# A change to a kernel

A Trainium2 kernel in raw Bass. Each change is traced through the code before it is run; then its result is given, and at the end why.

## The inputs

From the reference program:

~~~python
kernel_name = 'mk_xattn_ffn_d1_seqx_r8_822f3d'
~~~

The reference program's inputs, by name, type and shape:

~~~text
x: float32 [16, 128, 256]
ctx_2048: float32 [16, 128, 256]
L0_xattn_ssm_kernel: float32 [16, 256]
L0_xattn_D: float32 [16]
L0_ffn_w_gate: float32 [256, 8]
L0_ffn_W1: float32 [8, 256, 128]
L0_ffn_b1: float32 [8, 128]
L0_ffn_W2: float32 [8, 128, 256]
L0_ffn_b2: float32 [8, 256]
~~~

## The kernel

This version passes the check below.

~~~python
from contextlib import ExitStack
import concourse.bass as bass
from concourse import mybir
B, HD, L = 16, 128, 256
H, DH = 16, 8
E, I = 8, 128
P = 128
GB = 4
G = B // GB
NC = L // P
CB = NC * GB
TOK = GB * P
ND = DH // 2 + 1
NPAIR = ND * DH
W = DH + ND - 1
HS = 2
STEPS = H // HS
HALF = H // 2
RING = 4
ZW = 72
EPS = 1e-5
EULER = 2.718281828459045
def block_kernel(nc, x, k_src, toep_src, d_src, wgate, w1, b1t, w2, b2, out):
    F32 = mybir.dt.float32
    F32R = mybir.dt.float32r
    ALU = mybir.AluOpType
    ACT = mybir.ActivationFunctionType
    AX = mybir.AxisListType.X
    ctx = ExitStack()
    with ctx:
        def sb(name, shape, dt=F32):
            return ctx.enter_context(nc.sbuf_tensor(name, shape, dt))
        def pb(name):
            return ctx.enter_context(nc.psum_tensor(name, [P, 512], F32))
        def sem(name):
            return ctx.enter_context(nc.semaphore(name))
        toep = sb("toep", [P, H, L])
        w1h = sb("w1h", [P, NC, E, I], F32R)
        w1l = sb("w1l", [P, NC, E, I], F32R)
        w2h = sb("w2h", [P, E, L], F32R)
        w2l = sb("w2l", [P, E, L], F32R)
        wg_sb = sb("wg_sb", [P, NC, E])
        wgh = sb("wgh", [P, NC, E], F32R)
        wgl = sb("wgl", [P, NC, E], F32R)
        b1_sb = sb("b1_sb", [P, E])
        b2_sb = sb("b2_sb", [2 * E, L])
        b2h = sb("b2h", [2 * E, L], F32R)
        b2l = sb("b2l", [2 * E, L], F32R)
        d_sb = sb("d_sb", [P, H])
        ident = sb("ident", [P, P])
        ones = sb("ones", [P, P])
        rank_sb = sb("rank_sb", [P, GB, E])
        half = sb("half", [P, GB])
        euler = sb("euler", [P, GB])
        pick = sb("pick", [2 * E, E, P])
        pickr = sb("pickr", [2 * E, E, P], F32R)
        x_sb = sb("x_sb", [P, B, L])
        xn = sb("xn", [P, GB, L])
        kx = sb("kx", [P, H, NC, GB, W])
        qx = sb("qx", [P, H, NC, GB, W])
        kv = sb("kv", [P, RING, HS, CB * NPAIR])
        z = sb("z", [P, RING, HS, CB, ZW])
        o_sb = sb("o_sb", [P, CB, HD])
        st1 = sb("st1", [P, GB, 6])
        mo1 = sb("mo1", [P, 7, GB])
        rs1 = sb("rs1", [P, GB])
        sh1 = sb("sh1", [P, GB])
        st2 = sb("st2", [P, GB, 6])
        mo2 = sb("mo2", [P, 7, GB])
        rs2 = sb("rs2", [P, GB])
        sh2 = sb("sh2", [P, GB])
        xn2 = sb("xn2", [P, GB, L])
        xh = sb("xh", [P, NC, TOK], F32R)
        xl = sb("xl", [P, NC, TOK], F32R)
        lT = sb("lT", [E, TOK])
        lmax = sb("lmax", [P, GB])
        lsub = sb("lsub", [P, GB, E])
        lexp = sb("lexp", [P, GB, E])
        lsum = sb("lsum", [P, GB])
        lrec = sb("lrec", [P, GB])
        rest = sb("rest", [P, GB, E])
        second = sb("second", [P, GB])
        exp2 = sb("exp2", [P, GB])
        raw2 = sb("raw2", [P, GB])
        eq = sb("eq", [P, GB, E])
        eqr = sb("eqr", [P, GB, E])
        first = sb("first", [P, GB])
        tdif = sb("tdif", [P, GB])
        texp = sb("texp", [P, GB])
        tden = sb("tden", [P, GB])
        tw = sb("tw", [P, GB, 2])
        oh1 = sb("oh1", [P, GB, E])
        oh2 = sb("oh2", [P, GB, E])
        oh1w = sb("oh1w", [P, GB, E])
        oh2w = sb("oh2w", [P, GB, E])
        comb = sb("comb", [P, GB, E])
        combh = sb("combh", [P, GB, E], F32R)
        comb2 = sb("comb2", [P, GB, 2 * E])
        cT = sb("cT", [2 * E, TOK], F32R)
        hg = sb("hg", [P, RING, TOK])
        hw = sb("hw", [P, RING, TOK])
        hh = sb("hh", [P, E, TOK], F32R)
        hl = sb("hl", [P, E, TOK], F32R)
        diag = hg[:].rearrange("p r (q l) -> p (r q) l", l=P)
        w1_raw = hw[:].rearrange("p r (e i) -> p (r e) i", i=I).rearrange("p (c e) i -> p c e i", c=NC)
        w2_raw = hg[:].rearrange("p r (e l) -> p (r e) l", l=L)
        y_ps = [pb(f"y_ps{i}") for i in range(2)]
        m1_ps = [pb(f"m1_ps{i}") for i in range(2)]
        ob_ps = [pb(f"ob_ps{i}") for i in range(2)]
        tr_ps = [pb(f"tr_ps{i}") for i in range(2)]
        down_ps = m1_ps + ob_ps
        last_ps = y_ps + tr_ps
        x0_in = sem("x0_in")
        x_in = sem("x_in")
        kx_in = [sem(f"kx_in{i}") for i in range(2)]
        toep_in = [sem(f"toep_in{i}") for i in range(4)]
        d_in = sem("d_in")
        w_in = sem("w_in")
        stored = sem("stored")
        fill_ok = sem("fill_ok")
        consts = sem("consts")
        diag_ok = sem("diag_ok")
        toep_ok = sem("toep_ok")
        high_ok = sem("high_ok")
        low_ok = sem("low_ok")
        pick_ok = sem("pick_ok")
        moments1 = sem("moments1")
        rstd1 = sem("rstd1")
        shift1 = sem("shift1")
        xn_ok = sem("xn_ok")
        xnT_ps = sem("xnT_ps")
        qx_ok = [sem(f"qx_ok{i}") for i in range(2)]
        kv_ok = sem("kv_ok")
        y_ok = sem("y_ok")
        z_ok = sem("z_ok")
        fold1 = sem("fold1")
        fold2 = sem("fold2")
        fold3 = sem("fold3")
        o_ok = sem("o_ok")
        oT_ps = sem("oT_ps")
        x2_ok = sem("x2_ok")
        moments2 = sem("moments2")
        rstd2 = sem("rstd2")
        shift2 = sem("shift2")
        xn2_ok = sem("xn2_ok")
        x2T_ps = sem("x2T_ps")
        xh_ok = sem("xh_ok")
        xl_ok = sem("xl_ok")
        lT_ps = sem("lT_ps")
        lT_ok = sem("lT_ok")
        logit_ps = sem("logit_ps")
        route = sem("route")
        lexp_ok = sem("lexp_ok")
        exp2_ok = sem("exp2_ok")
        texp_ok = sem("texp_ok")
        cT_ps = sem("cT_ps")
        cT_ok = sem("cT_ok")
        m1_ok = sem("m1_ok")
        gelu_ok = sem("gelu_ok")
        cb_ok = sem("cb_ok")
        hw_ok = sem("hw_ok")
        hh_ok = sem("hh_ok")
        hl_ok = sem("hl_ok")
        hl2_ok = sem("hl2_ok")
        m2_ok = sem("m2_ok")
        out_ok = sem("out_ok")
        MOMENTS = 5
        PARTS = 4
        LOW_POOL = 5
        ROUTE_MAX, ROUTE_SECOND, ROUTE_PAIR = 2, 8, 16
        ROUTE = 25
        def after(eng, s, value):
            if not isinstance(value, int) or value > 0:
                eng.wait_ge(s, value)
        def batches(g, first, n):
            return bass.ds(g * GB + first, n)
        toep_rows = H // len(toep_in)
        block = ctx.enter_context(nc.Block())
        @block.sync
        def _(sp):
            def load_k(g, i):
                hs = slice(i * HALF, (i + 1) * HALF)
                src = k_src[bass.ds(g, 1), :, hs].rearrange("g p h n -> p (g h) n")
                sp.dma_start(kx[:, hs].rearrange("p h c b w -> p h (c b w)"), src).then_inc(kx_in[i], 16)
            def next_k(g):
                for i in range(2):
                    sp.wait_ge(kv_ok, g * STEPS + (i + 1) * (STEPS // 2))
                    load_k(g + 1, i)
            def store(n):
                for t in range(GB):
                    sp.wait_ge(out_ok, n * GB + t + 1)
                    sp.dma_start(out[batches(n, t, 1)].rearrange("b p l -> p b l"),
                                 x_sb[:, batches(n, t, 1), :]).then_inc(stored, 16)
            sp.dma_start(d_sb[:], d_src).then_inc(d_in, 16)
            sp.dma_start(x_sb[:, 0:GB, :], x[0:GB].rearrange("b p l -> p b l")).then_inc(x0_in, 16)
            load_k(0, 0)
            for i, s in enumerate(toep_in):
                h0 = i * toep_rows
                sp.dma_start(toep[:, h0:h0 + toep_rows, :], toep_src[:, h0:h0 + toep_rows, :]).then_inc(s, 16)
                if i == 0:
                    load_k(0, 1)
            sp.dma_start(x_sb[:, GB:B, :], x[GB:B].rearrange("b p l -> p b l")).then_inc(x_in, 16)
            for c in range(NC):
                sp.dma_start(w1_raw[:, c], w1[:, c * P:(c + 1) * P].rearrange("e p i -> p e i")).then_inc(w_in, 16)
            sp.wait_ge(toep_ok, len(toep_in))
            sp.dma_start(w2_raw[:], w2.rearrange("e i l -> i e l")).then_inc(w_in, 16)
            sp.dma_start(wg_sb[:], wgate.rearrange("(c p) e -> p c e", p=P)).then_inc(w_in, 16)
            sp.dma_start(b1_sb[:], b1t).then_inc(w_in, 16)
            sp.dma_start(b2_sb[0:E, :], b2).then_inc(w_in, 16)
            sp.dma_start(b2_sb[E:2 * E, :], b2).then_inc(w_in, 16)
            next_k(0)
            with nc.sync.Fori(1, G - 1) as g:
                next_k(g)
                store(g - 1)
            store(G - 2)
            store(G - 1)
            sp.wait_ge(stored, 16 * B)
        WEIGHTS = 7 * 16
        @block.tensor
        def _(pe):
            def product(o, parts, start, stop):
                (ah, al), (bh, bl) = parts
                nc.tensor.matmul(o, ah, bh, start=start, stop=False)
                nc.tensor.matmul(o, ah, bl, start=False, stop=False)
                return nc.tensor.matmul(o, al, bh, start=False, stop=stop)
            def inputs_T(n):
                after(pe, lT_ok, n - 1)
                after(pe, cT_ok, n - 1)
                pe.wait_ge(xn_ok, (n + 1) * GB)
                for c in range(NC):
                    for b in range(GB):
                        t = nc.tensor.transpose(tr_ps[c][:, b * P:(b + 1) * P],
                                                xn[:, b, c * P:(c + 1) * P], ident[:])
                    t.then_inc(xnT_ps, 1)
            def convolve(g, s, first=False):
                pe.wait_ge(kv_ok, g * STEPS + s + 1)
                for hh in range(HS):
                    h = s * HS + hh
                    if first and h % toep_rows == 0:
                        pe.wait_ge(toep_ok, h // toep_rows + 1)
                    after(pe, z_ok, g * H + h - 1)
                    yp, k = y_ps[h % 2], kv[:, s % RING, hh, :]
                    n = GB * NPAIR
                    nc.tensor.matmul(yp[:, 0:2 * n], toep[:, h, 0:P], k, start=True, stop=False)
                    nc.tensor.matmul(yp[:, n:2 * n], toep[:, h, P:2 * P], k[:, 0:n],
                                     start=False, stop=True).then_inc(y_ok, 1)
            def up(n, e):
                if e >= 2:
                    pe.wait_ge(gelu_ok, n * E + e - 1)
                else:
                    after(pe, out_ok, (n - 1) * GB + e + 1)
                for c in range(NC):
                    t = product(m1_ps[e % 2][:], ((w1h[:, c, e, :], w1l[:, c, e, :]), (xh[:, c, :], xl[:, c, :])),
                                c == 0, c == NC - 1)
                t.then_inc(m1_ok, 1)
            def combine_T(n):
                pe.wait_ge(route, (n + 1) * ROUTE)
                for t in range(GB):
                    last = nc.tensor.transpose(tr_ps[1][0:2 * E, t * P:(t + 1) * P], comb2[:, t, :], ident[:])
                last.then_inc(cT_ps, 1)
            def spread(n, e):
                if e == 0:
                    pe.wait_ge(cT_ok, n + 1)
                if e >= 2:
                    pe.wait_ge(hw_ok, n * E + e - 1)
                else:
                    after(pe, out_ok, n * GB + e - 1)
                nc.tensor.matmul(ob_ps[e % 2][:], pickr[:, e, :], cT[:], start=True, stop=True).then_inc(cb_ok, 1)
            def outputs(n, t, experts, last=False):
                if experts[0] == 0:
                    if last:
                        if t == 0:
                            pe.wait_ge(z_ok, (n + 1) * H)
                    elif t < 2:
                        pe.wait_ge(gelu_ok, n * E + 7 + t)
                    else:
                        pe.wait_ge(hw_ok, n * E + 5 + t)
                o = (last_ps if last else down_ps)[t][:, 0:L]
                tok = slice(t * P, (t + 1) * P)
                for e in experts:
                    if t == 0 and e < LOW_POOL:
                        pe.wait_ge(hl_ok, n * LOW_POOL + e + 1)
                    elif t == 0:
                        pe.wait_ge(hl2_ok, n * (E - LOW_POOL) + e - LOW_POOL + 1)
                    product(o, ((hh[:, e, tok], hl[:, e, tok]), (w2h[:, e, :], w2l[:, e, :])), e == 0, False)
                if experts[-1] == E - 1:
                    nc.tensor.matmul(o, cT[:, tok], b2h[:], start=False, stop=False)
                    nc.tensor.matmul(o, cT[:, tok], b2l[:], start=False, stop=True).then_inc(m2_ok, 1)
            def down(n, experts, last=False):
                for t in range(GB):
                    outputs(n, t, experts, last)
            def attention_T(g, nxt):
                pe.wait_ge(o_ok, (g + 1) * STEPS)
                for p in range(2):
                    if p == 0 and nxt:
                        pe.wait_ge(qx_ok[1], (g + 2) * NC)
                    for bb in range(2):
                        for c in range(NC):
                            t = nc.tensor.transpose(tr_ps[p][:, bb * L + c * P:bb * L + (c + 1) * P],
                                                    o_sb[:, c * GB + 2 * p + bb, :], ident[:])
                    t.then_inc(oT_ps, 1)
            def normed_T(g):
                pe.wait_ge(xn2_ok, (g + 1) * GB)
                for c in range(NC):
                    for b in range(GB):
                        t = nc.tensor.transpose(tr_ps[c][:, b * P:(b + 1) * P],
                                                xn2[:, b, c * P:(c + 1) * P], ident[:])
                    t.then_inc(x2T_ps, 1)
            def logits_T(g):
                pe.wait_ge(xl_ok, (g + 1) * NC)
                for c in range(NC):
                    m = product(tr_ps[0][0:E, :], ((wgh[:, c, :], wgl[:, c, :]), (xh[:, c, :], xl[:, c, :])),
                                c == 0, c == NC - 1)
                m.then_inc(lT_ps, 1)
            def logits(g):
                pe.wait_ge(lT_ok, g + 1)
                for t in range(GB):
                    m = nc.tensor.matmul(tr_ps[1][:, t * E:(t + 1) * E], lT[:, t * P:(t + 1) * P], ident[0:E, 0:E],
                                         start=True, stop=True)
                m.then_inc(logit_ps, 1)
            def iteration(t, prev, tail, nxt):
                n = t - 1
                if prev:
                    up(n, 3)
                    spread(n, 2)
                if tail:
                    convolve(t, 6, not prev)
                if prev:
                    up(n, 4)
                    spread(n, 3)
                    up(n, 5)
                if tail:
                    convolve(t, 7, not prev)
                if prev:
                    spread(n, 4)
                    up(n, 6)
                    spread(n, 5)
                    up(n, 7)
                if tail and nxt:
                    inputs_T(t + 1)
                if nxt:
                    convolve(t + 1, 0, not tail)
                    if not tail:
                        inputs_T(t + 1)
                if tail:
                    attention_T(t, nxt)
                if prev:
                    spread(n, 6)
                    spread(n, 7)
                if nxt:
                    convolve(t + 1, 1, not tail)
                if prev:
                    down(n, range(LOW_POOL))
                if tail:
                    normed_T(t)
                if prev:
                    outputs(n, 0, range(LOW_POOL, E))
                    outputs(n, 1, range(LOW_POOL, E))
                if tail:
                    if not prev:
                        pe.wait_ge(high_ok, PARTS)
                        pe.wait_ge(low_ok, 1)
                    logits_T(t)
                if nxt:
                    convolve(t + 1, 2, not tail)
                if prev:
                    outputs(n, 2, range(LOW_POOL, E))
                if tail:
                    logits(t)
                if prev:
                    outputs(n, 3, range(LOW_POOL, E))
                if nxt:
                    convolve(t + 1, 3, not tail)
                if tail:
                    if not prev:
                        pe.wait_ge(low_ok, PARTS)
                        pe.wait_ge(pick_ok, 1)
                    up(t, 0)
                    up(t, 1)
                    combine_T(t)
                    up(t, 2)
                    spread(t, 0)
                if nxt:
                    convolve(t + 1, 4, not tail)
                if tail:
                    spread(t, 1)
                if nxt:
                    convolve(t + 1, 5, not tail)
            def last_group(n):
                up(n, 3)
                spread(n, 2)
                for e in range(4, E):
                    up(n, e)
                    spread(n, e - 1)
                    down(n, range(e - 4, e - 3), True)
                spread(n, E - 1)
                down(n, range(E - 4, E), True)
            pe.wait_ge(consts, 1)
            iteration(-1, False, False, True)
            iteration(0, False, True, True)
            with nc.tensor.Fori(1, G - 1) as t:
                iteration(t, True, True, True)
            iteration(G - 1, True, True, False)
            last_group(G - 1)
        @block.scalar
        def _(act):
            def inputs(n, i):
                after(act, z_ok, (n - 1) * H + (i + 1) * HALF)
                hs = slice(i * HALF, (i + 1) * HALF)
                for c in range(NC):
                    act.wait_ge(xnT_ps, n * NC + c + 1)
                    src = tr_ps[c][:].rearrange("p (b h i) -> p b h i", b=GB, h=H)[:, :, hs, :]
                    d = qx[:, hs, c, :, :].rearrange("p h b w -> p b h w")
                    nc.scalar.copy(d[:, :, :, 0:DH], src)
                    nc.scalar.copy(d[:, :, :, DH:W], src[:, :, :, 0:W - DH]).then_inc(qx_ok[i], 1)
            def norm(g, dst, rs, sh, shift, done):
                act.wait_ge(shift, g + 1)
                for b in range(GB):
                    nc.scalar.activation(dst[:, b, :], x_sb[:, batches(g, b, 1), :].rearrange("p b l -> p (b l)"),
                                         ACT.Identity, bias=sh[:, b:b + 1], scale=rs[:, b:b + 1]).then_inc(done, 1)
            def norm1(n):
                after(act, xnT_ps, n * NC)
                norm(n, xn, rs1, sh1, shift1, xn_ok)
            def normed(g):
                after(act, x2T_ps, g * NC)
                norm(g, xn2, rs2, sh2, shift2, xn2_ok)
                after(act, m1_ok, g * E)
                for c in range(NC):
                    act.wait_ge(x2T_ps, g * NC + c + 1)
                    nc.scalar.copy(xh[:, c, :], tr_ps[c][:]).then_inc(xh_ok, 1)
                act.wait_ge(lT_ps, g + 1)
                nc.scalar.copy(lT[:], tr_ps[0][0:E, :]).then_inc(lT_ok, 1)
            def gelu(n, e):
                act.wait_ge(m1_ok, n * E + e + 1)
                if e >= RING:
                    act.wait_ge(hw_ok, n * E + e - RING + 1)
                nc.scalar.activation(hg[:, e % RING, :], m1_ps[e % 2][:], ACT.Gelu,
                                     bias=b1_sb[:, e:e + 1], scale=1.0).then_inc(gelu_ok, 1)
            def high(n, e):
                act.wait_ge(hw_ok, n * E + e + 1)
                nc.scalar.copy(hh[:, e, :], hw[:, e % RING, :]).then_inc(hh_ok, 1)
            def combine(n):
                act.wait_ge(cT_ps, n + 1)
                nc.scalar.copy(cT[:], tr_ps[1][0:2 * E, :]).then_inc(cT_ok, 1)
            def router(n):
                act.wait_ge(route, n * ROUTE + 2)
                nc.scalar.activation(lexp[:], lsub[:], ACT.Exp).then_inc(lexp_ok, 1)
            def iteration(t, prev, tail, nxt):
                n = t - 1
                if prev:
                    gelu(n, 4)
                    gelu(n, 5)
                    high(n, 2)
                if nxt:
                    norm1(t + 1)
                if prev:
                    high(n, 3)
                if nxt:
                    inputs(t + 1, 0)
                if prev:
                    gelu(n, 6)
                    gelu(n, 7)
                if nxt:
                    inputs(t + 1, 1)
                if prev:
                    for e in range(4, E):
                        high(n, e)
                if tail:
                    normed(t)
                    router(t)
                    if not prev:
                        act.wait_ge(low_ok, PARTS)
                    gelu(t, 0)
                    gelu(t, 1)
                    combine(t)
                    gelu(t, 2)
                    high(t, 0)
                    gelu(t, 3)
                    high(t, 1)
            norm1(0)
            inputs(0, 0)
            inputs(0, 1)
            act.wait_ge(w_in, WEIGHTS)
            for dst, src in ((wgh, wg_sb[:]), (w1h, w1_raw), (w2h, w2_raw), (b2h, b2_sb[:])):
                nc.scalar.copy(dst[:], src).then_inc(high_ok, 1)
            iteration(0, False, True, True)
            with nc.scalar.Fori(1, G - 1) as t:
                iteration(t, True, True, True)
            iteration(G - 1, True, True, False)
            for e in range(4, E):
                gelu(G - 1, e)
                high(G - 1, e - 2)
            high(G - 1, E - 2)
            high(G - 1, E - 1)
        @block.vector
        def _(dve):
            def norm(g, st, mo, moments):
                k = [0]
                def step(ins):
                    k[0] += 1
                    ins.then_inc(moments, 1)
                    if k[0] < MOMENTS:
                        dve.wait_ge(moments, g * MOMENTS + k[0])
                for b in range(GB):
                    last = nc.vector.bn_stats(st[:, b, :], x_sb[:, batches(g, b, 1), :].rearrange("p b l -> p (b l)"))
                step(last)
                nc.vector.tensor_tensor(mo[:, 0], st[:, :, 1], st[:, :, 4], ALU.add)
                nc.vector.tensor_tensor(mo[:, 1], st[:, :, 1], st[:, :, 4], ALU.subtract)
                step(nc.vector.tensor_tensor(mo[:, 2], st[:, :, 2], st[:, :, 5], ALU.add))
                nc.vector.tensor_scalar(mo[:, 3], mo[:, 0], -0.5, None, ALU.mult)
                step(nc.vector.scalar_tensor_tensor(mo[:, 4], mo[:, 1], L / 4, mo[:, 1], ALU.mult, ALU.mult))
                step(nc.vector.tensor_tensor(mo[:, 5], mo[:, 4], mo[:, 2], ALU.add))
                step(nc.vector.tensor_scalar(mo[:, 6], mo[:, 5], 1 / L, EPS, ALU.mult, ALU.add))
                assert k[0] == MOMENTS
            def norm1(n):
                norm(n, st1, mo1, moments1)
            def norm2(g):
                norm(g, st2, mo2, moments2)
            def times_q(g, h):
                s, hh_ = h // HS, h % HS
                if h % HALF == 0:
                    dve.wait_ge(qx_ok[h // HALF], (g + 1) * NC)
                if hh_ == 0:
                    after(dve, o_ok, g * STEPS + s - RING + 1)
                dve.wait_ge(y_ok, g * H + h + 1)
                yv = y_ps[h % 2][:, 0:CB * NPAIR].rearrange("p (c d i) -> p c d i", c=CB, d=ND)
                q = qx[:, h, :, :, :].rearrange("p c b w -> p (c b) w")
                q_far = bass.AP(tensor=q.tensor, offset=q.offset, ap=[*q.ap[:2], [1, ND], [1, DH]])
                rows = z[:, s % RING, hh_, :, :]
                nc.vector.tensor_tensor(rows[:, :, 0:NPAIR].rearrange("p c (d i) -> p c d i", d=ND),
                                        yv, q_far, ALU.mult)
                q_near = bass.AP(tensor=q.tensor, offset=q.offset, ap=[*q.ap[:2], [0, ND - 2], [1, DH]])
                lo = NPAIR + 1
                mirror = rows[:, :, lo:lo + (ND - 2) * (DH + 1)].rearrange(
                    "p c (d i) -> p c d i", d=ND - 2)[:, :, :, 0:DH]
                nc.vector.tensor_tensor(mirror, yv[:, :, 1:ND - 1, :], q_near, ALU.mult).then_inc(z_ok, 1)
            def fold(g, s, k):
                if k == 0:
                    dve.wait_ge(z_ok, g * H + (s + 1) * HS)
                else:
                    dve.wait_ge(fold1, g * STEPS + s + 1)
                n = 32 >> k
                zz = z[:, s % RING].rearrange("p h c w -> p (h c) w")
                nc.vector.tensor_tensor(zz[:, :, 0:n], zz[:, :, 0:n], zz[:, :, n:2 * n],
                                        ALU.add).then_inc((fold1, fold2)[k], 1)
            def attend(g, s):
                for k in range(HS):
                    times_q(g, s * HS + k)
                    if s:
                        fold(g, s - 1, k)
            def attend_rest(g):
                for k in range(2):
                    fold(g, STEPS - 1, k)
            def residual(g):
                for p in range(2):
                    dve.wait_ge(oT_ps, g * 2 + p + 1)
                    xs = x_sb[:, batches(g, 2 * p, 2), :]
                    nc.vector.tensor_tensor(xs, xs, tr_ps[p][:].rearrange("p (b l) -> p b l", b=2),
                                            ALU.add).then_inc(x2_ok, 1)
            def stepper(n, done):
                k = [done]
                def step(ins, wait=True):
                    k[0] += 1
                    ins.then_inc(route, 1)
                    if wait:
                        dve.wait_ge(route, n * ROUTE + k[0])
                    return k[0]
                return step
            def wide(ap):
                return bass.AP(tensor=ap.tensor, offset=ap.offset, ap=[*ap.ap[:2], [0, E]])
            def router_max(n):
                step = stepper(n, 0)
                lg = tr_ps[1][:, 0:GB * E].rearrange("p (t e) -> p t e", t=GB)
                dve.wait_ge(logit_ps, n + 1)
                step(nc.vector.reduce_max(lmax[:], lg, AX))
                done = step(nc.vector.tensor_tensor(lsub[:], lg, wide(lmax[:]), ALU.subtract), wait=False)
                assert done == ROUTE_MAX
            def router_top(n):
                step = stepper(n, ROUTE_MAX)
                def first_of(found, oh):
                    step(nc.vector.tensor_tensor(eqr[:], found, rank_sb[:], ALU.mult))
                    step(nc.vector.reduce_max(first[:], eqr[:], AX))
                    step(nc.vector.tensor_tensor(oh, rank_sb[:], wide(first[:]), ALU.is_equal))
                dve.wait_ge(route, n * ROUTE + ROUTE_MAX)
                step(nc.vector.tensor_scalar(eq[:], lsub[:], 0.0, None, ALU.is_equal))
                first_of(eq[:], oh1[:])
                step(nc.vector.scalar_tensor_tensor(rest[:], oh1[:], -3e38, lsub[:], ALU.mult, ALU.add))
                done = step(nc.vector.reduce_max(second[:], rest[:], AX))
                assert done == ROUTE_SECOND
                step(nc.vector.tensor_tensor(eq[:], rest[:], wide(second[:]), ALU.is_equal))
                first_of(eq[:], oh2[:])
                dve.wait_ge(lexp_ok, n + 1)
                step(nc.vector.reduce_sum(lsum[:], lexp[:], AX))
                step(nc.vector.reciprocal(lrec[:], lsum[:]))
                dve.wait_ge(exp2_ok, n + 1)
                step(nc.vector.tensor_tensor(raw2[:], exp2[:], lrec[:], ALU.mult))
                done = step(nc.vector.tensor_tensor(tdif[:], raw2[:], lrec[:], ALU.subtract), wait=False)
                assert done == ROUTE_PAIR
            def router_combine(n):
                step = stepper(n, ROUTE_PAIR)
                dve.wait_ge(texp_ok, n + 1)
                step(nc.vector.tensor_scalar(tden[:], texp[:], 1.0, None, ALU.add))
                step(nc.vector.reciprocal(tw[:, :, 0], tden[:]))
                step(nc.vector.tensor_tensor(tw[:, :, 1], texp[:], tw[:, :, 0], ALU.mult))
                step(nc.vector.tensor_tensor(oh1w[:], oh1[:], wide(tw[:, :, 0]), ALU.mult), wait=False)
                step(nc.vector.tensor_tensor(oh2w[:], oh2[:], wide(tw[:, :, 1]), ALU.mult))
                step(nc.vector.tensor_tensor(comb[:], oh1w[:], oh2w[:], ALU.add))
                step(nc.vector.tensor_copy(combh[:], comb[:]))
                step(nc.vector.tensor_copy(comb2[:, :, 0:E], combh[:].bitcast(F32)), wait=False)
                done = step(nc.vector.tensor_tensor(comb2[:, :, E:2 * E], comb[:], combh[:].bitcast(F32),
                                                    ALU.subtract), wait=False)
                assert done == ROUTE
            def weigh(n, e):
                dve.wait_ge(gelu_ok, n * E + e + 1)
                dve.wait_ge(cb_ok, n * E + e + 1)
                if e >= RING:
                    dve.wait_ge(hh_ok, n * E + e - RING + 1)
                    dve.wait_ge(hl_ok, n * LOW_POOL + e - RING + 1)
                nc.vector.tensor_tensor(hw[:, e % RING, :], hg[:, e % RING, :], ob_ps[e % 2][:],
                                        ALU.mult).then_inc(hw_ok, 1)
            def low(n, e):
                dve.wait_ge(hh_ok, n * E + e + 1)
                nc.vector.tensor_tensor(hl[:, e, :], hw[:, e % RING, :], hh[:, e, :].bitcast(F32),
                                        ALU.subtract).then_inc(hl2_ok, 1)
            def weight_low(i):
                part, full, high = ((wgl, wg_sb[:], wgh), (w1l, w1_raw, w1h), (w2l, w2_raw, w2h),
                                    (b2l, b2_sb[:], b2h))[i]
                dve.wait_ge(high_ok, i + 1)
                nc.vector.tensor_tensor(part[:], full, high[:].bitcast(F32), ALU.subtract).then_inc(low_ok, 1)
            def lows(g):
                for c in range(NC):
                    dve.wait_ge(xh_ok, g * NC + c + 1)
                    nc.vector.tensor_tensor(xl[:, c, :], tr_ps[c][:], xh[:, c, :].bitcast(F32),
                                            ALU.subtract).then_inc(xl_ok, 1)
            def finish(n, t, last=False):
                dve.wait_ge(m2_ok, n * GB + t + 1)
                xs = x_sb[:, batches(n, t, 1), :].rearrange("p b l -> p (b l)")
                nc.vector.tensor_tensor(xs, xs, (last_ps if last else down_ps)[t][:, 0:L], ALU.add).then_inc(out_ok, 1)
            def iteration(t, prev, tail, nxt):
                n = t - 1
                if tail:
                    if nxt:
                        norm1(t + 1)
                    attend(t, 6)
                if prev:
                    weigh(n, 2)
                    weigh(n, 3)
                if tail:
                    attend(t, 7)
                    attend_rest(t)
                if prev:
                    weigh(n, 4)
                    weigh(n, 5)
                if nxt:
                    attend(t + 1, 0)
                if tail:
                    residual(t)
                    dve.wait_ge(x2_ok, (t + 1) * 2)
                if prev:
                    weigh(n, 6)
                if tail:
                    norm2(t)
                if prev:
                    weigh(n, 7)
                if nxt:
                    attend(t + 1, 1)
                if prev:
                    for e in range(LOW_POOL, E):
                        low(n, e)
                elif tail:
                    weight_low(0)
                    weight_low(1)
                if tail:
                    lows(t)
                    if not prev:
                        weight_low(2)
                        weight_low(3)
                if nxt:
                    attend(t + 1, 2)
                if prev:
                    finish(n, 0)
                if tail:
                    router_max(t)
                    router_top(t)
                if prev:
                    finish(n, 1)
                    finish(n, 2)
                if tail:
                    router_combine(t)
                if prev:
                    finish(n, 3)
                if nxt:
                    attend(t + 1, 3)
                if tail:
                    weigh(t, 0)
                if nxt:
                    attend(t + 1, 4)
                if tail:
                    weigh(t, 1)
                if nxt:
                    attend(t + 1, 5)
            nc.vector.memset(z[:, :, :, :, NPAIR:ZW], 0.0)
            dve.wait_ge(x0_in, 16)
            norm1(0)
            for i, s in enumerate(toep_in):
                dve.wait_ge(diag_ok, i + 1)
                dve.wait_ge(s, 16)
                hs = slice(i * toep_rows, (i + 1) * toep_rows)
                nc.vector.tensor_tensor(toep[:, hs, 0:P], toep[:, hs, 0:P], diag[:, hs], ALU.add).then_inc(toep_ok, 1)
            iteration(-1, False, False, True)
            dve.wait_ge(consts, 2)
            nc.vector.tensor_copy(pickr[:], pick[:]).then_inc(pick_ok, 1)
            dve.wait_ge(x_in, 16)
            iteration(0, False, True, True)
            with nc.vector.Fori(1, G - 1) as t:
                iteration(t, True, True, True)
            iteration(G - 1, True, True, False)
            for e in range(2, E):
                weigh(G - 1, e)
            for e in range(LOW_POOL, E):
                low(G - 1, e)
            for t in range(GB):
                finish(G - 1, t, True)
        @block.gpsimd
        def _(pool):
            def rstd(g, mo, rs, sh, moments, rstd_, shift):
                pool.wait_ge(moments, (g + 1) * MOMENTS)
                nc.gpsimd.tensor_tensor(rs[:], mo[:, 6], half[:], ALU.pow).then_inc(rstd_, 1)
                pool.wait_ge(rstd_, g + 1)
                nc.gpsimd.tensor_tensor(sh[:], mo[:, 3], rs[:], ALU.mult).then_inc(shift, 1)
            def rstd_1(n):
                rstd(n, mo1, rs1, sh1, moments1, rstd1, shift1)
            def rstd_2(g):
                rstd(g, mo2, rs2, sh2, moments2, rstd2, shift2)
            def pairs(g, s):
                if s % (STEPS // 2) == 0:
                    pool.wait_ge(kx_in[s * HS // HALF], (g + 1) * 16)
                after(pool, y_ok, g * H + (s - RING + 1) * HS)
                k = kx[:, s * HS:(s + 1) * HS].rearrange("p h c b w -> p (h c b) w")
                near = bass.AP(tensor=k.tensor, offset=k.offset, ap=[*k.ap[:2], [0, ND], [1, DH]])
                far = bass.AP(tensor=k.tensor, offset=k.offset, ap=[*k.ap[:2], [1, ND], [1, DH]])
                dst = kv[:, s % RING].rearrange("p h (c d i) -> p (h c) d i", d=ND, i=DH)
                nc.gpsimd.tensor_tensor(dst, near, far, ALU.mult).then_inc(kv_ok, 1)
            def folds(g, s):
                zz = z[:, s % RING].rearrange("p h c w -> p (h c) w")
                n = g * STEPS + s + 1
                pool.wait_ge(fold2, n)
                nc.gpsimd.tensor_tensor(zz[:, :, 0:8], zz[:, :, 0:8], zz[:, :, 8:16], ALU.add).then_inc(fold3, 1)
                pool.wait_ge(fold3, n)
                if s == 0:
                    after(pool, oT_ps, g * 2)
                dst = o_sb[:, :, s * HS * DH:(s + 1) * HS * DH].rearrange("p c (h j) -> p h c j", h=HS)
                zh = z[:, s % RING]
                nc.gpsimd.tensor_tensor(dst, zh[:, :, :, 0:8], zh[:, :, :, 64:72], ALU.add).then_inc(o_ok, 1)
            def low(n, e):
                pool.wait_ge(hh_ok, n * E + e + 1)
                nc.gpsimd.tensor_tensor(hl[:, e, :], hw[:, e % RING, :], hh[:, e, :].bitcast(F32),
                                        ALU.subtract).then_inc(hl_ok, 1)
            def second_exp(n):
                pool.wait_ge(route, n * ROUTE + ROUTE_SECOND)
                nc.gpsimd.tensor_tensor(exp2[:], euler[:], second[:], ALU.pow).then_inc(exp2_ok, 1)
            def pair_exp(n):
                pool.wait_ge(route, n * ROUTE + ROUTE_PAIR)
                nc.gpsimd.tensor_tensor(texp[:], euler[:], tdif[:], ALU.pow).then_inc(texp_ok, 1)
            def iteration(t, prev, tail, nxt):
                n = t - 1
                if tail and nxt:
                    rstd_1(t + 1)
                    pairs(t + 1, 0)
                if prev:
                    low(n, 0)
                    low(n, 1)
                if tail:
                    folds(t, 5)
                if prev:
                    low(n, 2)
                if tail:
                    folds(t, 6)
                    folds(t, 7)
                    if nxt:
                        pairs(t + 1, 1)
                if prev:
                    low(n, 3)
                    low(n, 4)
                if nxt:
                    pairs(t + 1, 2)
                if tail:
                    rstd_2(t)
                if nxt:
                    pairs(t + 1, 3)
                    folds(t + 1, 0)
                    pairs(t + 1, 4)
                    folds(t + 1, 1)
                if tail:
                    second_exp(t)
                    pair_exp(t)
                if nxt:
                    pairs(t + 1, 5)
                    folds(t + 1, 2)
                    pairs(t + 1, 6)
                    folds(t + 1, 3)
                    pairs(t + 1, 7)
                    folds(t + 1, 4)
            nc.gpsimd.memset(half[:], -0.5)
            nc.gpsimd.memset(euler[:], EULER)
            nc.gpsimd.memset(ones[:], 1.0).then_inc(fill_ok, 1)
            pool.wait_ge(fill_ok, 1)
            nc.gpsimd.affine_select(ident[:], ones[:], [[-1, P]], compare_op=ALU.is_equal, fill=0.0,
                                    base=0, channel_multiplier=1).then_inc(consts, 1)
            pool.wait_ge(d_in, 16)
            for i in range(len(toep_in)):
                d_wide = bass.AP(tensor=d_sb, offset=i * toep_rows, ap=[[H, P], [1, toep_rows], [0, P]])
                nc.gpsimd.affine_select(diag[:, i * toep_rows:(i + 1) * toep_rows], d_wide, [[0, toep_rows], [-1, P]],
                                        compare_op=ALU.is_equal, fill=0.0, base=0,
                                        channel_multiplier=1).then_inc(diag_ok, 1)
            pairs(0, 0)
            rstd_1(0)
            pairs(0, 1)
            nc.gpsimd.iota(rank_sb[:], [[0, GB], [-1, E]], base=E, channel_multiplier=0,
                           allow_small_or_imprecise_dtypes=True)
            nc.gpsimd.memset(pick[:], 0.0).then_inc(fill_ok, 1)
            for r in range(2):
                pool.wait_ge(fill_ok, 2 + r)
                nc.gpsimd.affine_select(pick[:], pick[:], [[-1, E], [0, P]], compare_op=ALU.not_equal, fill=1.0,
                                        base=-r * E, channel_multiplier=1).then_inc((fill_ok, consts)[r], 1)
            iteration(-1, False, False, True)
            iteration(0, False, True, True)
            with nc.gpsimd.Fori(1, G - 1) as t:
                iteration(t, True, True, True)
            iteration(G - 1, True, True, False)
            iteration(G, True, False, False)
def kernel(x, ctx_2048, L0_xattn_ssm_kernel, L0_xattn_D, L0_ffn_w_gate, L0_ffn_W1, L0_ffn_b1, L0_ffn_W2, L0_ffn_b2):
    import numpy as np
    import concourse.bacc as bacc
    from concourse.bass_utils import run_bass_kernel_spmd as run
    nc = bacc.Bacc("TRN2", target_bir_lowering=False, num_devices=1)
    ssm = np.asarray(L0_xattn_ssm_kernel)
    k = np.asarray(ctx_2048).reshape(G, GB, H, DH, NC, P).transpose(0, 5, 2, 4, 1, 3)
    ahead = np.concatenate([np.zeros((H, P), ssm.dtype), ssm], axis=1)
    arrays = {
        "x": np.asarray(x),
        "k": np.concatenate([k, k[..., :W - DH]], axis=-1).reshape(G, P, H, CB * W),
        "ssm": np.stack([ahead[:, P - m:P - m + L] for m in range(P)]),
        "d": np.broadcast_to(np.asarray(L0_xattn_D)[None, :], (P, H)),
        "w_gate": np.asarray(L0_ffn_w_gate),
        "w1": np.asarray(L0_ffn_W1),
        "b1t": np.asarray(L0_ffn_b1).T,
        "w2": np.asarray(L0_ffn_W2),
        "b2": np.asarray(L0_ffn_b2),
    }
    arrays = {name: np.ascontiguousarray(a) for name, a in arrays.items()}
    args = [nc.dram_tensor(name, a.shape, mybir.dt.from_np(a.dtype), kind="ExternalInput").ap()
            for name, a in arrays.items()]
    out = nc.dram_tensor("out", (B, HD, L), mybir.dt.float32, kind="ExternalOutput").ap()
    block_kernel(nc, *args, out)
    r = run(nc, [arrays], core_ids=[0])
    return r.results[0]["out"]
~~~

## The check

Each version is built for the chip and then run in the instruction-level simulator with its race detector on. The run must end, and the outputs must be finite and agree with the reference within bounds. A version can fail by a data race, a semaphore race, a deadlock, NaN or inf, wrong values, a read of memory that it has not written, or a refusal by the build. The simulator fills memory that was never written with NaN and refuses most reads of bytes that still belong to an earlier tile.

## Change 1, to the kernel above

~~~diff
--- before.py
+++ after.py
@@ -111,6 +111,7 @@
         down_ps = m1_ps + ob_ps
         last_ps = y_ps + tr_ps
         x0_in = sem("x0_in")
+        x1_in = sem("x1_in")
         x_in = sem("x_in")
         kx_in = [sem(f"kx_in{i}") for i in range(2)]
         toep_in = [sem(f"toep_in{i}") for i in range(4)]
@@ -123,6 +124,7 @@
         toep_ok = sem("toep_ok")
         high_ok = sem("high_ok")
         low_ok = sem("low_ok")
+        w1l_ok = sem("w1l_ok")
         pick_ok = sem("pick_ok")
         moments1 = sem("moments1")
         rstd1 = sem("rstd1")
@@ -191,15 +193,17 @@
                     sp.wait_ge(out_ok, n * GB + t + 1)
                     sp.dma_start(out[batches(n, t, 1)].rearrange("b p l -> p b l"),
                                  x_sb[:, batches(n, t, 1), :]).then_inc(stored, 16)
+            sp.dma_start(x_sb[:, 0:GB, :], x[0:GB].rearrange("b p l -> p b l")).then_inc(x0_in, 16)
             sp.dma_start(d_sb[:], d_src).then_inc(d_in, 16)
-            sp.dma_start(x_sb[:, 0:GB, :], x[0:GB].rearrange("b p l -> p b l")).then_inc(x0_in, 16)
             load_k(0, 0)
             for i, s in enumerate(toep_in):
                 h0 = i * toep_rows
                 sp.dma_start(toep[:, h0:h0 + toep_rows, :], toep_src[:, h0:h0 + toep_rows, :]).then_inc(s, 16)
                 if i == 0:
                     load_k(0, 1)
-            sp.dma_start(x_sb[:, GB:B, :], x[GB:B].rearrange("b p l -> p b l")).then_inc(x_in, 16)
+                if i == 1:
+                    sp.dma_start(x_sb[:, GB:2 * GB, :], x[GB:2 * GB].rearrange("b p l -> p b l")).then_inc(x1_in, 16)
+            sp.dma_start(x_sb[:, 2 * GB:B, :], x[2 * GB:B].rearrange("b p l -> p b l")).then_inc(x_in, 16)
             for c in range(NC):
                 sp.dma_start(w1_raw[:, c], w1[:, c * P:(c + 1) * P].rearrange("e p i -> p e i")).then_inc(w_in, 16)
             sp.wait_ge(toep_ok, len(toep_in))
@@ -226,12 +230,13 @@
             def inputs_T(n):
                 after(pe, lT_ok, n - 1)
                 after(pe, cT_ok, n - 1)
-                pe.wait_ge(xn_ok, (n + 1) * GB)
-                for c in range(NC):
-                    for b in range(GB):
+                for b in range(GB):
+                    pe.wait_ge(xn_ok, n * GB + b + 1)
+                    for c in range(NC):
                         t = nc.tensor.transpose(tr_ps[c][:, b * P:(b + 1) * P],
                                                 xn[:, b, c * P:(c + 1) * P], ident[:])
-                    t.then_inc(xnT_ps, 1)
+                        if b == GB - 1:
+                            t.then_inc(xnT_ps, 1)
             def convolve(g, s, first=False):
                 pe.wait_ge(kv_ok, g * STEPS + s + 1)
                 for hh in range(HS):
@@ -300,12 +305,13 @@
                                                     o_sb[:, c * GB + 2 * p + bb, :], ident[:])
                     t.then_inc(oT_ps, 1)
             def normed_T(g):
-                pe.wait_ge(xn2_ok, (g + 1) * GB)
-                for c in range(NC):
-                    for b in range(GB):
+                for b in range(GB):
+                    pe.wait_ge(xn2_ok, g * GB + b + 1)
+                    for c in range(NC):
                         t = nc.tensor.transpose(tr_ps[c][:, b * P:(b + 1) * P],
                                                 xn2[:, b, c * P:(c + 1) * P], ident[:])
-                    t.then_inc(x2T_ps, 1)
+                        if b == GB - 1:
+                            t.then_inc(x2T_ps, 1)
             def logits_T(g):
                 pe.wait_ge(xl_ok, (g + 1) * NC)
                 for c in range(NC):
@@ -361,11 +367,13 @@
                         pe.wait_ge(high_ok, PARTS)
                         pe.wait_ge(low_ok, 1)
                     logits_T(t)
+                    if not prev:
+                        logits(t)
                 if nxt:
                     convolve(t + 1, 2, not tail)
                 if prev:
                     outputs(n, 2, range(LOW_POOL, E))
-                if tail:
+                if tail and prev:
                     logits(t)
                 if prev:
                     outputs(n, 3, range(LOW_POOL, E))
@@ -373,7 +381,8 @@
                     convolve(t + 1, 3, not tail)
                 if tail:
                     if not prev:
-                        pe.wait_ge(low_ok, PARTS)
+                        pe.wait_ge(low_ok, PARTS - 1)
+                        pe.wait_ge(w1l_ok, 1)
                         pe.wait_ge(pick_ok, 1)
                     up(t, 0)
                     up(t, 1)
@@ -451,9 +460,8 @@
                     gelu(n, 4)
                     gelu(n, 5)
                     high(n, 2)
-                if nxt:
-                    norm1(t + 1)
-                if prev:
+                    if nxt:
+                        norm1(t + 1)
                     high(n, 3)
                 if nxt:
                     inputs(t + 1, 0)
@@ -469,7 +477,7 @@
                     normed(t)
                     router(t)
                     if not prev:
-                        act.wait_ge(low_ok, PARTS)
+                        act.wait_ge(low_ok, PARTS - 1)
                     gelu(t, 0)
                     gelu(t, 1)
                     combine(t)
@@ -480,6 +488,7 @@
             norm1(0)
             inputs(0, 0)
             inputs(0, 1)
+            norm1(1)
             act.wait_ge(w_in, WEIGHTS)
             for dst, src in ((wgh, wg_sb[:]), (w1h, w1_raw), (w2h, w2_raw), (b2h, b2_sb[:])):
                 nc.scalar.copy(dst[:], src).then_inc(high_ok, 1)
@@ -613,6 +622,8 @@
             def weigh(n, e):
                 dve.wait_ge(gelu_ok, n * E + e + 1)
                 dve.wait_ge(cb_ok, n * E + e + 1)
+                if e == 0 and isinstance(n, int) and n == 0:
+                    dve.wait_ge(w1l_ok, 1)
                 if e >= RING:
                     dve.wait_ge(hh_ok, n * E + e - RING + 1)
                     dve.wait_ge(hl_ok, n * LOW_POOL + e - RING + 1)
@@ -622,11 +633,9 @@
                 dve.wait_ge(hh_ok, n * E + e + 1)
                 nc.vector.tensor_tensor(hl[:, e, :], hw[:, e % RING, :], hh[:, e, :].bitcast(F32),
                                         ALU.subtract).then_inc(hl2_ok, 1)
-            def weight_low(i):
-                part, full, high = ((wgl, wg_sb[:], wgh), (w1l, w1_raw, w1h), (w2l, w2_raw, w2h),
-                                    (b2l, b2_sb[:], b2h))[i]
-                dve.wait_ge(high_ok, i + 1)
-                nc.vector.tensor_tensor(part[:], full, high[:].bitcast(F32), ALU.subtract).then_inc(low_ok, 1)
+            def weight_low(part, full, high, highs):
+                dve.wait_ge(high_ok, highs)
+                nc.vector.tensor_tensor(part, full, high[:].bitcast(F32), ALU.subtract).then_inc(low_ok, 1)
             def lows(g):
                 for c in range(NC):
                     dve.wait_ge(xh_ok, g * NC + c + 1)
@@ -639,7 +648,7 @@
             def iteration(t, prev, tail, nxt):
                 n = t - 1
                 if tail:
-                    if nxt:
+                    if prev and nxt:
                         norm1(t + 1)
                     attend(t, 6)
                 if prev:
@@ -668,18 +677,21 @@
                     for e in range(LOW_POOL, E):
                         low(n, e)
                 elif tail:
-                    weight_low(0)
-                    weight_low(1)
+                    weight_low(wgl[:], wg_sb[:], wgh, 1)
                 if tail:
                     lows(t)
                     if not prev:
-                        weight_low(2)
-                        weight_low(3)
+                        weight_low(w2l[:], w2_raw, w2h, 3)
+                        weight_low(b2l[:], b2_sb[:], b2h, 4)
+                        dve.wait_ge(consts, 2)
+                        nc.vector.tensor_copy(pickr[:], pick[:]).then_inc(pick_ok, 1)
+                        router_max(t)
+                        router_top(t)
                 if nxt:
                     attend(t + 1, 2)
                 if prev:
                     finish(n, 0)
-                if tail:
+                if tail and prev:
                     router_max(t)
                     router_top(t)
                 if prev:
@@ -707,11 +719,11 @@
                 dve.wait_ge(s, 16)
                 hs = slice(i * toep_rows, (i + 1) * toep_rows)
                 nc.vector.tensor_tensor(toep[:, hs, 0:P], toep[:, hs, 0:P], diag[:, hs], ALU.add).then_inc(toep_ok, 1)
+            dve.wait_ge(x1_in, 16)
+            norm1(1)
             iteration(-1, False, False, True)
-            dve.wait_ge(consts, 2)
-            nc.vector.tensor_copy(pickr[:], pick[:]).then_inc(pick_ok, 1)
+            iteration(0, False, True, True)
             dve.wait_ge(x_in, 16)
-            iteration(0, False, True, True)
             with nc.vector.Fori(1, G - 1) as t:
                 iteration(t, True, True, True)
             iteration(G - 1, True, True, False)
@@ -765,7 +777,8 @@
             def iteration(t, prev, tail, nxt):
                 n = t - 1
                 if tail and nxt:
-                    rstd_1(t + 1)
+                    if prev:
+                        rstd_1(t + 1)
                     pairs(t + 1, 0)
                 if prev:
                     low(n, 0)
@@ -792,6 +805,9 @@
                     pairs(t + 1, 4)
                     folds(t + 1, 1)
                 if tail:
+                    if not prev:
+                        pool.wait_ge(high_ok, 2)
+                        nc.gpsimd.tensor_tensor(w1l[:], w1_raw, w1h[:].bitcast(F32), ALU.subtract).then_inc(w1l_ok, 1)
                     second_exp(t)
                     pair_exp(t)
                 if nxt:
@@ -816,6 +832,8 @@
             pairs(0, 0)
             rstd_1(0)
             pairs(0, 1)
+            pool.wait_ge(xn_ok, GB)
+            rstd_1(1)
             nc.gpsimd.iota(rank_sb[:], [[0, GB], [-1, E]], base=E, channel_multiplier=0,
                            allow_small_or_imprecise_dtypes=True)
             nc.gpsimd.memset(pick[:], 0.0).then_inc(fill_ok, 1)
~~~

### Trace

1. Hunks in order.
- New semaphores `x1_in`, `w1l_ok`.
- SP: x0 load before d; the x load is split into batches 4..7 (`x1_in`) and 8..15 (`x_in`).
- PE `inputs_T` and `normed_T`: b outer, per-batch waits on `xn_ok` / `xn2_ok`; increments on b == 3; banks `tr_ps[0..1]`.
- PE iteration 0: `logits(0)` directly after `logits_T(0)`; waits become `low_ok >= 3`, `w1l_ok >= 1`.
- ACT: `norm1(t+1)` only under prev; `norm1(1)` moves to the prologue; `low_ok >= 3`.
- DVE: `weigh(0,0)` waits `w1l_ok`; the w1 low part is removed; `pickr` copy and router move after `lows(0)`; `norm1(1)` moves to the prologue; the `x_in` wait moves after iteration 0.
- Pool: `rstd_1(1)` moves to the prologue behind `xn_ok >= 4`; new `w1l` subtract in iteration 0.

2. SP loads. `x0_in`, `x1_in` and `x_in` each get one DMA and a wait for 16. Group 1 is read by DVE `norm1(1)` after `dve.wait_ge(x1_in, 16)`, and by ACT through moments1, rstd1 and shift1. Group 2 is first read by DVE `norm1(2)` in the loop at t = 1, after `dve.wait_ge(x_in, 16)`. In iteration 0 DVE touches only group 0 of `x_sb`. Closed.

3. `inputs_T(n)`. For n = 0 the waits are `xn_ok` 1, 2, 3, 4, one per ACT activation. `xnT_ps` reaches 1 at (b=3, c=0) and 2 at (b=3, c=1). The Trainium skill, page "PSUM — Partial Sum Buffer", states that matmuls start and complete in program order, so count 1 covers all of bank `tr_ps[0]`. ACT then reads bank 0 while PE writes bank 1, which is a different bank. Could PE write before old readers finish, since it now starts at the first `xn_ok`? For n = 1, ACT `norm1(1)` follows `inputs(0, 1)`, but PE's own `convolve(0, 7)` waits `z_ok >= 14`. That needs `times_q(0, 8)`, which waited `qx_ok[1] >= 2`. Closed by that wait. For n = 2, 3 the waits `lT_ok`, `cT_ok` are unchanged. `normed_T(g)` needs `xn2_ok`, which follows `dve.wait_ge(x2_ok, (t + 1) * 2)`, so `residual` has finished reading `tr_ps`.

4. ACT `norm1(1)` in the prologue. It writes `xn` after `after(act, xnT_ps, 2)`, so the transposes of group 0 are complete. It waits `shift1 >= 2`. Counts: ACT `norm1` runs for n = 0, 1 (prologue), 2 (t = 1), 3 (t = 2), and not at t = 3 (nxt false). `xn_ok` ends at 16. DVE and Pool have the same four calls.

5. Pool `rstd_1(1)` writes `rs1` and `sh1`. Are the group 0 readers done? `pool.wait_ge(xn_ok, GB)` closes this. Progress: `xn_ok >= 4` needs only `shift1 >= 1`. `moments1 >= 10` needs DVE past the toep adds, whose `diag_ok` Pool issued earlier. No cycle.

6. DVE `norm1(1)` in the prologue overwrites `st1` and `mo1`. `st1` readers are the step-2 DVE ops of `norm1(0)`, behind `moments1` waits up to 4. The `mo1` readers also include Pool's `rstd_1(0)`:
- `tensor_tensor(rs[:], mo[:, 6], half[:], ALU.pow)`, incrementing `rstd1`;
- `tensor_tensor(sh[:], mo[:, 3], rs[:], ALU.mult)`, incrementing `shift1`.
DVE's writes are `tensor_scalar(mo[:, 3], mo[:, 0], -0.5, ...)` and the last step into `mo[:, 6]`. Does anything order these writes after Pool's reads?

7. DVE's waits between `norm1(0)` and `norm1(1)`: `diag_ok` 1..4, `toep_in[i]` at 16, `x1_in` at 16, and its own `moments1` 6..9. Pool's order is diag ×4, `pairs(0, 0)`, `rstd_1(0)`. So `diag_ok >= 4` is raised before `rstd_1(0)` is even issued and says nothing about it. `toep_in` and `x1_in` come from SP DMAs issued with no wait in front. DVE never waits on `rstd1`, `shift1`, `xn_ok` or `qx_ok` there. In the passing version `norm1(1)` came after `iteration(-1)`, whose `times_q(0, 0)` waited `qx_ok[0] >= 2`, which chains back through `xnT_ps`, `xn_ok` and `shift1 >= 1`. The move puts `norm1(1)` ahead of that wait. The new `pool.wait_ge(xn_ok, GB)` stands on Pool and does not hold DVE. The Trainium skill, page "Trainium Architecture — The Big Picture", states that engines synchronise only through semaphores. Finding: Pool's reads of `mo1[:, 3]` and `mo1[:, 6]` and DVE's overwrites have no ordering path on any schedule.

8. A related question on `moments1`. `pool.wait_ge(moments, 5)` can now be passed with the value anywhere from 5 to 10, as DVE continues to increment. All increments come from one engine in a chain, and the fifth is always the one that first meets the wait, so this is a monotone counter rather than an ambiguous wait. The consequence is the data hazard of step 7.

9. `w1l` on Pool. It reads `w1_raw` (alias of `hw`) and `w1h` after `high_ok >= 2`; that copy followed `w_in >= 112`. All operands are SBUF, and Pool's `low` writes an F32R tile in the same form. Overwrite of `hw`: `weigh(0, 0)` waits `w1l_ok`, and later `weigh` calls stand behind it on DVE. PE `up(0, 0)` waits `w1l_ok >= 1`. Progress: `high_ok` needs ACT past `norm1(1)` and SP past `toep_ok >= 4`, both reachable. Closed but for `folds(1, 1)`, which stands before the subtract on Pool (step 11).

10. `low_ok` now counts wgl = 1, w2l = 2, b2l = 3. `logits_T(0)` needs 1; PE and ACT wait 3 = `PARTS - 1`. `gelu(0, 0)` writes `hg` (alias `w2_raw`) after `low_ok >= 3`, which covers the w2l read. Closed.

11. Router in iteration 0. PE: `logits_T(0)` needs `xl_ok >= 2`; `logits(0)` needs `lT_ok >= 1` from ACT and writes `tr_ps[1]`, last read by `lows(0)`, complete at `xl_ok = 2`. DVE `router_top(0)` waits `exp2_ok >= 1`. Pool reaches `second_exp(0)` only after `folds(1, 0)` and `folds(1, 1)`. `folds(1, 1)` waits `fold2 >= 8 + 1 + 1 = 10`. `fold(1, 0, 1)` in `attend(1, 1)` brings `fold2` to 9; the tenth comes from `fold(1, 1, 1)` in `attend(1, 2)`. In the new order `attend(1, 2)` stands after `router_top(0)` on DVE. So DVE waits `exp2_ok >= 1`, Pool waits `fold2 >= 10`, and each needs the other. Before the change `attend(t + 1, 2)` preceded the router. Finding: a certain deadlock in iteration 0.

12. Weighing. Two faults. The unordered `mo1` accesses of step 7 happen in the prologue: DVE `norm1(1)` and Pool `rstd_1(0)` both execute long before iteration 0, and no semaphore path links them on any schedule. The cycle of step 11 is also certain but is met later, at `router_top(0)`. With the race detector on, the `mo1` pair should be reported first; if it were missed, or the build looked for cycles, the run would end in the deadlock. The forecast is a data race on `mo1`, with the hang second.

Verdict before the run: it fails with a data race (chance of passing: 2 in 100).

### Result

The version failed with a data race.

~~~text
RaceCondition: Single-core race (core 0)
WRITE(mo1) without proper synchronization with prior op READ(mo1) which is Pool instruction #16, but this WRITE is only synchronized with Pool instructions through #13.
Prior Instruction I-2560 :  PL TensorTensor wait:S[rstd1]>=1 out=[dt.float32@sh1_set:[[4, 128], [1, 4]]] in=[dt.float32@mo1_set+12:[[28, 128], [1, 4]], dt.float32@rs1_set:[[4, 128], [1, 4]]] op=AluOpType.mult  update:S[shift1]++1
Current Instruction I-1601 : DVE TensorScalarPtr wait:S[moments1]>=7 out=[dt.float32@mo1_set+12:[[28, 128], [1, 4]]] in=[dt.float32@mo1_set:[[28, 128], [1, 4]], -0.5] op0=AluOpType.mult reverse0=False op1=AluOpType.bypass reverse1=False apply_transpose=False is_tensor_scalar_addr=False is_scalar_tensor_tensor=False is_tensor_tensor_scan=False negate_second_output=False 
~~~

## Trying a fix

Step 7 found the reported race: I-2560 is Pool's `shift1` multiply reading `mo1[:, 3]`, and I-1601 is DVE's overwrite in `norm1(1)`. DVE must wait for `shift1 >= 1`. Step 11's cycle remains behind it, so `second_exp(0)` must precede `folds(1, 1)`.

~~~diff
--- before.py
+++ after.py
@@ -721,4 +721,5 @@
                 nc.vector.tensor_tensor(toep[:, hs, 0:P], toep[:, hs, 0:P], diag[:, hs], ALU.add).then_inc(toep_ok, 1)
             dve.wait_ge(x1_in, 16)
+            dve.wait_ge(shift1, 1)
             norm1(1)
             iteration(-1, False, False, True)
@@ -804,4 +805,6 @@
                     folds(t + 1, 0)
                     pairs(t + 1, 4)
+                    if tail and not prev:
+                        second_exp(t)
                     folds(t + 1, 1)
                 if tail:
@@ -809,5 +812,6 @@
                         pool.wait_ge(high_ok, 2)
                         nc.gpsimd.tensor_tensor(w1l[:], w1_raw, w1h[:].bitcast(F32), ALU.subtract).then_inc(w1l_ok, 1)
-                    second_exp(t)
+                    else:
+                        second_exp(t)
                     pair_exp(t)
                 if nxt:
~~~

`shift1 >= 1` follows both Pool reads of `mo1`, and Pool reaches it without needing `norm1(1)`. In iteration 0, `route >= 8` needs no tenth `fold2`, so `exp2_ok` frees DVE for `attend(1, 2)`. `pair_exp(0)` may stay later, because `router_combine(0)` follows that attend. Later iterations keep their order. The main risk is another hidden hazard in the moved router or the Pool subtract; the recounted waits show none, so a pass is likely. Chance of passing: 88 in 100.

The patched version passed the check.

The run confirms that the patched version meets neither race nor hang; it was not run on a chip. The wait cures the race with the needed order; both hunks ran together, so neither is proven alone. It gives up the overlap of DVE's `norm1(1)` with Pool's `rstd_1(0)`. A second `mo1` buffer for group 1 is another place to mend. The early router, the hoisted `norm1(1)` and Pool's `w1l` subtract stay.

## Why change 1 failed

The rule comes from the Trainium skill, page "Trainium Architecture — The Big Picture": engines synchronise only through semaphores. Before the change, the `qx_ok[0] >= 2` wait in `times_q(0, 0)` protected `mo1`.

On a chip, a late Pool would build group 0's shift from group 1's mean (not run).

For the traced cycle, the rule is that an engine must raise what another waits for before it waits on that engine's later work.

The trace in hindsight. Steps 6 and 7 decided it: they named the accesses in the message and the wait that the move bypassed. The result settles the doubt in step 12: the detector reported the `mo1` pair before any hang. The cycle of step 11 recounts correctly (`fold2` at 9 after `attend(1, 1)`, 10 needed), but no run showed it, since the patched version had both mends. Step 9 rested the legality of the F32R write on Pool on the existing `low`; the patched version keeps that instruction and builds.

To carry over. When the next group's producer is hoisted earlier on its engine, list the waits it now precedes, and check that each single-buffered tile it rewrites still has a semaphore path from the other engine's last read. A wait added on the reading engine does not hold the writer.
